# A change to a kernel

A Trainium2 kernel in raw Bass. Each change is traced through the code before it is run; then its result is given, and at the end why.

## The inputs

From the reference program:

~~~python
kernel_name = 'mk_gps_d1_gnn_r8_17e58e'
~~~

The reference program's inputs, by name, type and shape:

~~~text
x: float32 [1250, 512]
src: int32 [21250]
dst: int32 [21250]
edge_weight: float32 [21250]
L0_gnn_Wm: float32 [512, 256]
L0_gnn_bm: float32 [256]
L0_gnn_W1: float32 [512, 128]
L0_gnn_b1: float32 [128]
L0_gnn_gamma: float32 [128]
L0_gnn_beta: float32 [128]
L0_gnn_W2: float32 [128, 512]
L0_gnn_b2: float32 [512]
L0_mix_Wq: float32 [512, 512]
L0_mix_bq: float32 [512]
L0_mix_Wk: float32 [512, 512]
L0_mix_bk: float32 [512]
L0_mix_Wv: float32 [512, 512]
L0_mix_bv: float32 [512]
L0_mix_Wp: float32 [512, 512]
L0_mix_bp: float32 [512]
L0_ffn_Ws: float32 [512, 8]
L0_ffn_bs: float32 [8]
L0_ffn_W1: float32 [8, 512, 256]
L0_ffn_b1: float32 [8, 256]
L0_ffn_W2: float32 [8, 256, 512]
L0_ffn_b2: float32 [8, 512]
~~~

## The kernel

This version passes the check below. Parts that the changes do not touch are left out, as marked.

~~~python
from contextlib import ExitStack
import numpy as np
import concourse.bass as bass
import concourse.mybir as mybir
F32 = mybir.dt.float32
I32 = mybir.dt.int32
I16 = mybir.dt.int16
F16 = mybir.dt.float16
BF16 = mybir.dt.bfloat16
F32R = mybir.dt.float32r
ALU = mybir.AluOpType
ACT = mybir.ActivationFunctionType
X = mybir.AxisListType.X
N, D, NE = 1250, 512, 21250
TP, NT = 125, 10
KD = D // 128
H, DH = 8, 64
MD, GH = D // 2, D // 4
E, F = 8, 256
KF = F // 128
EC = NE // TP
CH = 128
NC = (N + E * (CH - 1)) // CH
RING = 8
PADID = 2000
W_ROW = D + 4
R_P, R_RS, R_NM = D, D + 1, D + 2
LN_EPS = 1e-5
WIN = 250
NW = N // WIN
AW = WIN + 1
NB = NT * NW
LC = 20
NL = -(-EC // LC)
NBH = NB // 2
# ... lines 36 to 49 stand in the diff
BW2 = 2 * AW
NBK = NB // 2
RESET_AT = 511
HALF = 112
# ... lines 54 to 56 left out
DT = 6
CONSTS, CW = {}, 0
for _n, _w in (("ident", 128), ("ones", 128), ("cols", WIN), ("buck", NB), ("chunks", 2), ("trash", 1),
# ... lines 60 to 63 left out
for _n, _w in (("before", 128), ("buck", 2 * NB), ("cols", WIN), ("ones", 128)):
# ... lines 65 to 79 left out
REGION = 41184
WN = 3 * D
WP = WN + MD
PAIRS = NCH // 2
# ... lines 84 to 89 stand in the diff
            return ctx.enter_context(nc.sbuf_tensor(name, shape, dt))
        def sem(name):
            return ctx.enter_context(nc.semaphore(name))
        slots = nc.dram_tensor("slots", [SLOTS, RW], F32).ap()
        x1_rows = nc.dram_tensor("x1_rows", [N, W_ROW], F32).ap()
        cst = sb("cst", [128, CW])
        hlf = sb("hlf", [128, HW], F16)
# ... lines 97 to 108 left out
        def bias(name):
# ... lines 110 to 115 left out
        before, zero_col = half("before"), half("before")[:, 0:1]
        base = (nc.sbuf_usable_end - 4 * REGION) // 32 * 32
        def place(name, col, shape, dt=F32):
            return nc.alloc_sbuf_tensor_at(name, shape, dt, offset=base + 4 * col)
# ... lines 120 to 130 left out
        wp_hi = place("wp_hi", 34264, [128, KD, D], F32R)
        wp_lo = place("wp_lo", 36312, [128, KD, D], F32R)
        qT = place("qT", 0, [128, KD, N])
        ao = k_sb
# ... lines 135 to 141 stand in the diff
        lot_tmp = place("lot_tmp", E0 + 5376, [TP, LC])
        bucket = place("bucket", E0 + 5400, [TP, NL * LC], F16)
        src_i = place("src_i", E0 + 5496, [TP, EC], I32)
        dst_i = place("dst_i", E0 + 5672, [TP, EC], I32)
        d_hi = place("d_hi", E0 + 5848, [TP, EC], I32)
        wraw = place("wraw", E0 + 6496, [TP, EC])
# ... lines 148 to 157 stand in the diff
        adj = place("adj", 0, [TP, NB * AW + SPARE * BW2])
        adjw = adj[:, 0:NB * AW].rearrange("p (t w n) -> p t w n", t=NT, w=NW)
        adjT_hi = place("adjT_hi", 13560, [TP, NT, N], F32R)
# ... lines 161 to 179 stand in the diff
        hid = place("hid", 26568, [TP, 2, 2, GH])
        hidT = place("hidT", 27080, [128, 2, WIN])
        upd = place("upd", 27584, [TP, 2, D])
        x2T = place("x2T", 28608, [128, 2, KD, TP])
# ... lines 184 to 188 left out
        row_hot = place("row_hot", 25136, [TP, NT, CH], F16)
        chunk_tag = place("chunk_tag", 25776, [TP, NT, NC], F16)
        rec_c = rec_all[:, 0:RING * W_ROW].rearrange("p (r n) -> p r n", r=RING)
        h_sb = place("h_sb", 25864, [128, 2, F])
        hT = place("hT", 26376, [128, 2, KF, CH])
        hT_hi = place("hT_hi", 26888, [128, 2, KF, CH], F32R)
        hT_lo = place("hT_lo", 27400, [128, 2, KF, CH], F32R)
# ... lines 196 to 204 left out
        top = sb("top", [TP, 4])
# ... lines 206 to 222 left out
        rs = sb("rs", [TP, NT])
        rse = sb("rse", [TP, NT])
# ... lines 225 to 245 left out
        bank = [banks[:, i, :] for i in range(8)]
# ... lines 247 to 267 left out
        ld_const, ld_half, ld_edge, ld_w, ld_bias, ld_small, ld_fold = (
            sem("ld_const"), sem("ld_half"), sem("ld_edge"), sem("ld_w"), sem("ld_bias"), sem("ld_small"),
            sem("ld_fold"))
        ld_x = [sem("ld_x0"), sem("ld_x1")]
        ld_wp, ld_w1, ld_b2, ld_bias2 = sem("ld_wp"), sem("ld_w1"), sem("ld_b2"), sem("ld_bias2")
        ld_wm = [sem(f"ld_wm{i}") for i in range(3)]
        ld_w2k = [sem(f"ld_w2k{i}") for i in range(4)]
        ld_rec = [sem(f"ld_rec{r}") for r in range(RING)]
# ... lines 276 to 283 stand in the diff
        pick_ok, lot_ok = sem("pick_ok"), sem("lot_ok")
        fold_ps, fold_hi, fold_ok = sem("fold_ps"), sem("fold_hi"), sem("fold_ok")
        w_hi_ok, w_lo_ok, xT_lo_ok, wp_hi_ok, wp_lo_ok, aoT_lo_ok = (
            sem("w_hi_ok"), sem("w_lo_ok"), sem("xT_lo_ok"), sem("wp_hi_ok"), sem("wp_lo_ok"), sem("aoT_lo_ok"))
        sum_ok, var_ok, std_ok, rstd_ok, xn_ok, xT_ps, xT_ok = (
            sem("sum_ok"), sem("var_ok"), sem("std_ok"), sem("rstd_ok"), sem("xn_ok"), sem("xT_ps"), sem("xT_ok"))
        q_ps, k_ps, v_ps, m_ps = sem("q_ps"), sem("k_ps"), sem("v_ps"), sem("m_ps")
        q_got, k_got, v_ok, m_ok = sem("q_got"), sem("k_got"), sem("v_ok"), sem("m_ok")
        top_ok, exp_ok, soft_ok, qT_ps, qT_ok, ctx_ps, ctx_ok, ctxd_zero = (
            sem("top_ok"), sem("exp_ok"), sem("soft_ok"), sem("qT_ps"), sem("qT_ok"), sem("ctx_ps"), sem("ctx_ok"),
            sem("ctxd_zero"))
        row_ps, row_ok = sem("row_ps"), sem("row_ok")
# ... lines 296 to 305 stand in the diff
        hidi_ok, comb_ok = sem("hidi_ok"), sem("comb_ok")
        hid_ps, hidc_ok, hn_ps, hvar_ok, hstd_ok, hn_ok, hT_ps, hidT_ok, upd_ps, upd_ok, relu_ok, x1_ok = (
            sem("hid_ps"), sem("hidc_ok"), sem("hn_ps"), sem("hvar_ok"), sem("hstd_ok"), sem("hn_ok"), sem("hT_ps"),
            sem("hidT_ok"), sem("upd_ps"), sem("upd_ok"), sem("relu_ok"), sem("x1_ok"))
        var2_ok, std2_ok, x2T_ps, x2T_ok, log_ps, log_ok, lexp_ok, route_ok, route_ps = (
            sem("var2_ok"), sem("std2_ok"), sem("x2T_ps"), sem("x2T_ok"), sem("log_ps"),
            sem("log_ok"), sem("lexp_ok"), sem("route_ok"), sem("route_ps"))
        fac_ok, fac_st, id_ok, exp_of = (
            sem("fac_ok"), sem("fac_st"), sem("id_ok"), sem("exp_of"))
        w2_hi_ok, w2_lo_ok, hT_hi_ok, hT_lo_ok = (
            sem("w2_hi_ok"), sem("w2_lo_ok"), sem("hT_hi_ok"), sem("hT_lo_ok"))
        xs_ok, xsT_ps, xsT_ok, h_ps, h_ok, hc_ps, gelu_ok, y_ps, y_ok, o_ok = (
            sem("xs_ok"), sem("xsT_ps"), sem("xsT_ok"), sem("h_ps"), sem("h_ok"), sem("hc_ps"), sem("gelu_ok"),
            sem("y_ps"), sem("y_ok"), sem("o_ok"))
        v_step = sem("v_step")
# ... lines 321 to 326 left out
        def ctx_copies(copy, h):
            s = slice(64 * h, 64 * h + 64)
            got = bank[7][s, 0:387].rearrange("p (k n) -> p k n", k=3)
# ... lines 330 to 335 left out
        def _(sp):
# ... lines 337 to 343 left out
            sp.wait_ge(zeros_set, 1)
            slots_v = slots.rearrange("(p a n) k -> p a (n k)", p=128, a=6)
            sp.dma_start(slots_v, zeros[:, :].unsqueeze(1).to_broadcast([128, 6, 72])).then_inc(slot_zero, 16)
# ... lines 347 to 361 left out
            sp.wait_ge(slot_st, 16 * P0)
            sp.dma_start(got[:, :, :], slots.rearrange("(p c) k -> p c k", p=128)).then_inc(ld_got, 16)
            sp.wait_ge(sort_hot, PCOLS // 2)
            sp.wait_ge(sort_act, PCOLS // 2)
# ... lines 366 to 373 left out
                split(sp, lambda a, b: x1_rows[t * TP + a:t * TP + b, 0:D], lambda a, b: rec[a:b, t, :], x1_st)
            sp.wait_ge(fac_ok, 1)
            sp.dma_start(x1_rows.rearrange("(t p) n -> p t n", p=TP)[:, :, D:W_ROW],
                         factors[:, :, :]).then_inc(fac_st, 16)
# ... lines 378 to 385 stand in the diff
                    pool.wait_ge(lot_ok, i + 1)
                for c in range(a, min(b, P0)):
                    pool.indirect_dma_start(slots, bass.IndirectOffsetOnAxis(ap=row_i[:, c:c + 1], axis=0),
                                            record[:, c, :], None).then_inc(slot_st, 16)
# ... lines 390 to 411 left out
        def _(pe):
            pe.wait_ge(ld_const, 16)
            pe.wait_ge(ld_half, 16)
            pe.wait_ge(top_col, 1)
            pe.transpose(bank[3][0:1, 0:TP], top[:, 0:1], ident[0:TP, 0:TP]).then_inc(top_row, 1)
# ... lines 417 to 423 left out
            pe.wait_ge(top_col, 2)
            pe.matmul(bank[4][0:TP, 0:1], ones[0:1, 0:TP], top[0:1, 2:3], start=True, stop=True).then_inc(top_row, 1)
# ... lines 426 to 429 left out
            pe.wait_ge(top_sb, 1)
# ... lines 431 to 478 left out
            def context(t):
# ... lines 480 to 488 left out
                for k in range(KD):
                    kk = k_sb[:, r, k * 128:(k + 1) * 128]
                    first, last = t == 0 and k == 0, t == NT - 1
                    mm = pe.matmul(ctx_at(k), kk, v_sb[:, r, k, :], start=first or (t == 0 and k == 3), stop=last,
                                   skip_group_check=True)
# ... lines 494 to 563 left out
            pe.wait_ge(mix_ok, NT)
            pe.wait_ge(col_ok, 1)
            for n in range(PCOLS // 2):
                pe.wait_ge(sort_hot, n + 1)
# ... lines 568 to 577 stand in the diff
                pe.matmul(bank[IDLE_IN][:, 0:WIN], ident, const("cols"), start=True, stop=True)
            in_at = [pe.alloc_register(f"in_at{i}") for i in range(BATCH)]
            new_at = [pe.alloc_register(f"new_at{i}") for i in range(HB)]
            def read_in(c):
                h = 0 if c + BATCH <= TP else 1
                n = min(BATCH, NCH - c)
                pe.load(in_at[0:n], at_i[h:h + 1, c - h * HALF:c - h * HALF + n])
            def read_new(p):
                n = min(HB, PAIRS - p)
                pe.load(new_at[0:n], at_i[2:3, p:p + n])
            read_new(0)
            for p in range(PAIRS):
# ... lines 590 to 595 left out
                if p >= 3:
                    pe.wait_ge(win_ok, p - 2)
                pe.matmul(flat_banks[:, bass.ds(at_new, 1)], before, zero_col, start=True, stop=False,
                          skip_group_check=True)
# ... lines 600 to 607 stand in the diff
                        mm = pe.matmul(flat_banks[:, bass.ds(at_in, AW)], s_hot[:, n % DB, i, q, :, j],
                                       d_hot[:, n % DB, q, :, j], start=False, stop=(i == WT - 1), skip_group_check=True)
                mm.then_inc(chunk_ps, 1)
            def adj_turn(t, part_):
# ... lines 612 to 619 left out
            def inward(t):
                for w in range(NW):
                    mm = pe.matmul(hid_at(w), msg[:, t, GH:MD], adjw[:, t, w, 0:WIN], start=(t == 0),
                                   stop=(t == NT - 1), skip_group_check=True)
# ... lines 624 to 626 left out
            pe.wait_ge(win_ok, PAIRS)
# ... lines 628 to 683 left out
            def both(step, w):
# ... lines 685 to 773 left out
        def _(dve):
            steps = [0]
            def own_step(ins):
                ins.then_inc(v_step, 1)
                steps[0] += 1
                dve.wait_ge(v_step, steps[0])
# ... lines 780 to 783 left out
            own_step(dve.tensor_scalar(d_hi[:, :], d_hi[:, :], 18, None, ALU.logical_shift_right))
            dve.scalar_tensor_tensor(bucket[:, 0:EC], s_hi[:, :], float(NW), d_hi[:, :], ALU.mult, ALU.add)
            dve.memset(bucket[:, EC:NL * LC], -1.0)
            dve.wait_ge(ld_w, 32)
            own_step(dve.tensor_reduce(top[:, 0:1], wraw[:, :], X, ALU.max))
            dve.engine_nop().then_inc(top_col, 1)
            dve.wait_ge(ld_half, 16)
            for i, b in enumerate(MARKED):
                a = MARKED[i - 1] if i else 0
                for n in range(a, b):
                    shape = [TP, NB, LC // 2, 2]
                    last = dve.tensor_tensor(hot[:, n, :, :].rearrange("p b (c j) -> p b c j", j=2),
                                             bucket[:, n * LC:n * LC + LC].rearrange("p (c j) -> p c j", j=2).unsqueeze(1)
                                             .to_broadcast(shape),
                                             half("buck")[0:TP, :].rearrange("p (b j) -> p b j", j=2).unsqueeze(2)
                                             .to_broadcast(shape), ALU.is_equal)
                last.then_inc(hot_ok, 1)
                if i == 0:
# ... lines 802 to 809 stand in the diff
            dve.tensor_reduce(upto[:, :].rearrange("p (a b) -> p a b", a=2),
                              banks[:, 1:3, 0:NBH * LC].rearrange("p a (b c) -> p a b c", c=LC), X, ALU.add).then_inc(count_ok, 1)
            dve.memset(prs[:, 2, :], 0.0)
            dve.wait_ge(top_row, 2)
            dve.tensor_copy(top[:, 3:4], bank[4][0:TP, 0:1]).then_inc(top_sb, 1)
            dve.wait_ge(total_ps, 1)
            own_step(dve.tensor_scalar(pr_i[:, 0, :], bank[3][0:TP, 256:256 + NB], float(CH - 1), None, ALU.add))
            own_step(dve.tensor_scalar(pr_i[:, 1, :], pr_i[:, 0, :], CH.bit_length() - 1, None,
# ... lines 818 to 820 left out
            own_step(dve.tensor_tensor(prs[:, 2, :], prs[:, 1, :], prs[:, 0, :], ALU.subtract))
            dve.wait_ge(count_ok, 1)
            own_step(dve.scalar_tensor_tensor(level[:, :], prs[:, 2, :], float(CH), upto[0:TP, :], ALU.mult, ALU.add))
            def pick(i):
# ... lines 825 to 837 left out
                with nc.allow_low_precision(reason="whole numbers up to SLOTS, one of them not zero"):
# ... lines 839 to 841 left out
                own_step(dve.tensor_scalar(slot_i[:, a:b], slot_i[:, a:b], 1.0, None, ALU.subtract))
            def finish_lot(i):
                a, b = LOTS[i]
                own_step(dve.tensor_scalar(s_hi[:, a:b], slot_i[:, a:b], CH.bit_length() - 1, None,
                                           ALU.logical_shift_right))
                own_step(dve.tensor_scalar(lot_tmp[:, 0:b - a], s_hi[:, a:b], -float(SLOTS - 1), None, ALU.mult))
                dve.scalar_tensor_tensor(row_i[:, a:b], slot_i[:, a:b], float(NCH), lot_tmp[:, 0:b - a], ALU.mult,
# ... lines 849 to 863 stand in the diff
                return dve.bn_stats(stat[:, t, :], rec[:, t, 0:D])
            pick(0)
            finish_lot(0)
            for t in range(DT):
                last = norm_stats(t)
            own_step(last)
            def chunk_tables():
                own_step(dve.tensor_copy(pr_i[:, 0, :], prs[:, 1, :]))
                dve.tensor_scalar(pr_i[:, 1, 0:NBK], pr_i[:, 0, 1:NB:2], 1, None, ALU.logical_shift_right)
                own_step(dve.tensor_scalar(pr_i[:, 1, NBK:NB], pr_i[:, 0, 1:NB:2], 1, None, ALU.subtract))
                own_step(dve.tensor_scalar(pr_i[:, 1, NBK:NB], pr_i[:, 1, NBK:NB], 1, None, ALU.logical_shift_right))
                own_step(dve.tensor_copy(prs[:, 2, :], pr_i[:, 1, :]))
                ends = prs[:, 1:2, :].to_broadcast([TP, 2, NB])
                chunks = const("chunks")[0:TP, :].unsqueeze(2).to_broadcast([TP, 2, NB])
                pair = const("chunks")[0:TP, 0:1].to_broadcast([TP, NB])
# ... lines 879 to 905 left out
            def low_part(i):
                dve.wait_ge(w_hi_ok, i + 1)
                a = i * D
                dve.tensor_tensor(w_lo[:, :, a:a + D], w_raw[:, :, a:a + D], w_hi[:, :, a:a + D],
                                  ALU.subtract).then_inc(w_lo_ok, 1)
            dve.wait_ge(fold_ps, 1)
            dve.tensor_copy(bias("m"), bank[4][0:TP, 0:MD]).then_inc(fold_ok, 1)
            dve.wait_ge(std_ok, 1)
            own_step(dve.reciprocal(rstd[:, :], std[:, :]))
            dve.scalar_tensor_tensor(nmr[:, :], mv[:, :, 0], -1.0, rstd[:, :], ALU.mult, ALU.mult).then_inc(rstd_ok, 1)
            low_part(0)
            def xT_split(t):
                dve.wait_ge(xT_ok, t + 1)
                dve.tensor_tensor(xT_lo[:, t % 2, :, :], bank[0][:, 0:KD * TP].rearrange("p (k n) -> p k n", k=KD),
                                  xT_hi[:, t % 2, :, :], ALU.subtract).then_inc(xT_lo_ok, 1)
# ... lines 921 to 923 left out
            for i in range(2):
                dve.wait_ge(fold_hi, i + 1)
                dve.tensor_tensor(w_lo[:, 2 * i:2 * i + 2, WN:WP], bank[(5, 7)[i]][:, :].rearrange("p (k n) -> p k n", k=2),
                                  w_hi[:, 2 * i:2 * i + 2, WN:WP], ALU.subtract).then_inc(fold_ok, 1)
            own_step(dve.memset(v_sb[:, :, :, 128:129], 1.0))
            dve.wait_ge(ld_bias, 16)
            for t in range(NT):
# ... lines 931 to 957 left out
                dve.tensor_tensor(msg[:, t, :], bank[6][0:TP, 0:MD], bias("m"), ALU.add).then_inc(m_ok, 1)
                dve.wait_ge(exp_ok, 2 * t + 2)
                own_step(dve.reciprocal(hrec[:, :, :], hsum[:, :, :]))
                for i in range(2):
                    last = dve.tensor_tensor(heads[i], heads[i], hrec[:, i, :].unsqueeze(2).to_broadcast([TP, H, DH]),
                                             ALU.mult)
                last.then_inc(soft_ok, 1)
            dve.wait_ge(wp_hi_ok, 1)
            for k in range(KD):
                dve.tensor_tensor(wp_lo[:, k, :], wp_raw[:, k, :], wp_hi[:, k, :], ALU.subtract).then_inc(wp_lo_ok, 1)
# ... lines 968 to 972 left out
            def aoT_split(t):
                dve.wait_ge(aoT_ok, t + 1)
                dve.tensor_tensor(xT_lo[:, t % 2, :, :], bank[5 + t % 2][:, 0:KD * TP].rearrange("p (k n) -> p k n", k=KD),
                                  xT_hi[:, t % 2, :, :], ALU.subtract).then_inc(aoT_lo_ok, 1)
            def attend(t):
# ... lines 978 to 980 left out
                for hf in range(2):
                    last = dve.reciprocal(rden[:, hf, :, :], num_at(t, hf)[:, :, 128:130])
                own_step(last)
                for hf in range(2):
                    last = dve.tensor_tensor(
# ... lines 986 to 988 left out
                last.then_inc(num_used, 1)
# ... lines 990 to 996 left out
            def sort_places(n):
                if n == 0:
                    dve.wait_ge(m_ps, NT)
                    dve.wait_ge(col_ok, 1)
                if n >= 2:
                    dve.wait_ge(sort_hot, n - 1)
                    dve.wait_ge(sort_act, n - 1)
                dve.tensor_tensor(row_one[:, n % 2, :, :], col_2[0:TP, 0:CH, :], of_pair(at_2[:, 0, :], n, CH),
                                  ALU.is_equal).then_inc(sort_one, 1)
                if n >= RS:
                    dve.wait_ge(sort_ps, n - RS + 1)
                dve.tensor_tensor(chunk_1h[:, n % RS, :, :], col_2[0:TP, 0:NCH, :], of_pair(at_2[:, 1, :], n, NCH), ALU.is_equal)
            def sort_parts(n):
                shape = [TP, VD, CH, 2]
                dve.wait_ge(sort_one, n + 1)
                dve.tensor_tensor(row_1h[:, n % RS, 0:VD, :, :], row_one[:, n % 2, :, :].unsqueeze(1).to_broadcast(shape),
                                  sort_v[:, 0:VD, 2 * n:2 * n + 2].unsqueeze(2).to_broadcast(shape), ALU.mult).then_inc(sort_hot, 1)
            for t in range(NT):
                attend(t)
                if t == 0:
                    dve.wait_ge(row_ps, 1)
                    dve.wait_ge(ld_bias2, 16)
# ... lines 1019 to 1081 stand in the diff
            def turn_copy(n):
                t, part_ = n // 3, n % 3
                lo, hi = (0, 4, 8)[part_], (4, 8, 10)[part_]
                dve.wait_ge(turn_a, n + 1)
                dve.tensor_tensor(adjT_lo[t // 2][:, lo:hi, t % 2 * TP:(t % 2 + 1) * TP],
                                  turn_at(n)[0:TP, 0:(hi - lo) * TP].rearrange("p (j n) -> p j n", j=hi - lo),
                                  adjT_hi[:, lo:hi, t * TP:(t + 1) * TP], ALU.subtract).then_inc(turn_v, 1)
            def scale_in(t):
                a = msg[:, t:t + 2, GH:MD]
                dve.tensor_tensor(a, a, rinv[:, t:t + 2].unsqueeze(2).to_broadcast([TP, 2, GH]), ALU.mult).then_inc(in_ok, 1)
# ... lines 1092 to 1094 left out
            for t in range(NT):
# ... lines 1096 to 1099 left out
                if t == 5:
                    dve.wait_ge(out_split, 1)
                    dve.tensor_tensor(out_lo[:, :, 0:GH], msg[:, :, 0:GH], out_hi[:, :, :], ALU.subtract).then_inc(out_split, 1)
                last = dve.tensor_tensor(rec[:, t, :], rec[:, t, :], bias("p"), ALU.add)
            own_step(last)
            def hid_var(w):
                dve.wait_ge(hn_ps, w + 1)
                for i in range(2):
                    t = 2 * w + i
                    last = dve.tensor_scalar(comb[:, w % 2, i, :], bank[0][0:TP, (2 + i) * GH:(3 + i) * GH], rinv[:, t:t + 1], None,
# ... lines 1110 to 1114 left out
                for i in range(2):
                    last = dve.bn_stats(stat[:, 2 * w + i, :], comb[:, w % 2, i, :])
                own_step(last)
                for i in range(2):
                    last = dve.bn_aggr(mv[:, 2 * w + i, :], stat[:, 2 * w + i, :])
                last.then_inc(hvar_ok, 1)
            def hid_norm(w):
# ... lines 1122 to 1125 left out
                for i in range(2):
                    t = 2 * w + i
                    last = dve.tensor_scalar(hid[:, w % 2, i, :], comb[:, w % 2, i, :], mv[:, t, 0:1],
                                             rstd[:, t:t + 1], ALU.subtract, ALU.mult)
                last.then_inc(hn_ok, 1)
            def upd_bias(t):
# ... lines 1132 to 1134 left out
                dve.tensor_tensor(upd[:, t % 2, :], upd_at(t), bias("g2"), ALU.add).then_inc(upd_ok, 1)
# ... lines 1136 to 1181 left out
            dve.tensor_tensor(oh16[:, :, :], prefer, over_e(best[:, :]), ALU.is_equal).then_inc(route_ok, 1)
# ... lines 1183 to 1201 left out
            shape = [TP, NT, CH // 2, 2]
# ... lines 1203 to 1207 left out
            dve.tensor_tensor(chunk_tag[:, :, :], chunk_hot[:, :, :],
                              const("tag")[0:TP, :].unsqueeze(2).to_broadcast([TP, NT, NC]), ALU.mult).then_inc(route_ok, 1)
# ... lines 1210 to 1212 left out
            dve.tensor_scalar(own_i[:, :], ownf[:, :], float(E - 1), None, ALU.min).then_inc(exp_of, 1)
            dve.wait_ge(route_ps, 2)
            own_step(dve.tensor_scalar(idf[:, :], bank[6][:, 0:NC], -1.0, float(PADID), ALU.mult, ALU.add))
            dve.tensor_scalar(get_i[:, :], idf[:, :], float(N - 1), None, ALU.min).then_inc(id_ok, 1)
# ... lines 1217 to 1222 left out
            def finish(c):
# ... lines 1224 to 1230 left out
                dve.scalar_tensor_tensor(o_sb[:, c % 2, :], y_sb[:, c % 2, :],
                                         rec_c[:, c % RING, R_P:R_P + 1], rec_c[:, c % RING, 0:D], ALU.mult, ALU.add).then_inc(o_ok, 1)
            def hT_split(c):
                dve.wait_ge(hT_hi_ok, c + 1)
                dve.tensor_tensor(hT_lo[:, c % 2, :, :], hT[:, c % 2, :, :], hT_hi[:, c % 2, :, :],
                                  ALU.subtract).then_inc(hT_lo_ok, 1)
# ... lines 1237 to 1244 left out
                    h_copy(c + 1)
                dve.wait_ge(ld_rec[c % RING], 16 * (c // RING + 1))
                finish(c)
        @block.scalar
# ... lines 1249 to 1256 stand in the diff
            last.then_inc(sum_ok, 1)
            act.wait_ge(sum_ok, 2)
            act.activation(mv[:, DT:NT, 0], x_sum[:, 0, :], ACT.Copy, scale=1.0 / D)
            act.activation(x_sum[:, 1, :], x_sum[:, 0, :], ACT.Copy, scale=-1.0 / D).then_inc(sum_ok, 1)
            act.wait_ge(sum_ok, 3)
            for t in range(DT, NT):
                last = act.activation(q_sb[:, t - DT, :], rec[:, t, 0:D], ACT.Square, bias=x_sum[:, 1, t - DT:t - DT + 1],
                                      accum_out=x_sum[:, 2, t - DT:t - DT + 1])
            last.then_inc(sum_ok, 1)
            act.wait_ge(sum_ok, 4)
            act.activation(mv[:, DT:NT, 1], x_sum[:, 2, :], ACT.Copy, scale=1.0 / D).then_inc(var_ok, 1)
            def high_part(i):
                act.wait_ge(ld_wm[i], 16)
                a = i * D
                act.activation(w_hi[:, :, a:a + D], w_raw[:, :, a:a + D], ACT.Copy).then_inc(w_hi_ok, 1)
            high_part(0)
            act.wait_ge(var_ok, DT + 1)
            act.activation(std[:, :], mv[:, :, 1], ACT.Sqrt, bias=const("eps")[0:TP, :]).then_inc(std_ok, 1)
            act.wait_ge(rstd_ok, 1)
            def norm(t):
                if t >= 2:
                    act.wait_ge(xT_ps, t - 1)
                act.activation(xn[:, t % 2, :], rec[:, t, 0:D], ACT.Identity, bias=nmr[:, t:t + 1],
                               scale=rstd[:, t:t + 1]).then_inc(xn_ok, 1)
            norm(0)
            def x_copy(t):
# ... lines 1283 to 1285 left out
                act.activation(xT_hi[:, t % 2, :, :],
                               bank[0][:, 0:KD * TP].rearrange("p (k n) -> p k n", k=KD), ACT.Copy).then_inc(xT_ok, 1)
            def q_copy(t):
# ... lines 1289 to 1291 left out
                act.activation(qT[:, :, t * TP:(t + 1) * TP],
                               bank[1][:, 0:KD * TP].rearrange("p (k n) -> p k n", k=KD), ACT.Copy).then_inc(qT_ok, 1)
# ... lines 1294 to 1297 left out
            for i in range(2):
                act.wait_ge(fold_ps, i + 2)
                act.activation(w_hi[:, 2 * i:2 * i + 2, WN:WP], bank[(5, 7)[i]][:, :].rearrange("p (k n) -> p k n", k=2),
                               ACT.Copy).then_inc(fold_hi, 1)
            for t in range(NT):
                if t + 1 < NT:
                    x_copy(t + 1)
                for i, a in enumerate((q_sb[:, t, :], k_sb[:, t % 2, :])):
                    act.wait_ge(top_ok, 2 * t + i + 1)
                    for h in range(H):
                        ah = a[:, h * DH:(h + 1) * DH]
                        last = act.activation(ah, ah, ACT.Exp, bias=hmax[:, i, h:h + 1], accum_out=hsum[:, i, h:h + 1])
                    last.then_inc(exp_ok, 1)
                    if i == 0 and t + 2 < NT:
                        norm(t + 2)
                if t == NT - 2:
                    act.wait_ge(ld_wp, 32)
                    act.wait_ge(pick_ok, 5)
                    act.activation(wp_hi[:, :, :], wp_raw[:, :, :], ACT.Copy).then_inc(wp_hi_ok, 1)
# ... lines 1317 to 1319 left out
                act.activation(v_sb[:, t % 2, :, 0:128], bank[5][0:TP, :].rearrange("p (k n) -> p k n", k=KD),
                               ACT.Copy).then_inc(v_ok, 1)
# ... lines 1322 to 1326 left out
            ctx_copies(lambda dst, src: act.activation(dst, src, ACT.Copy), 1).then_inc(ctx_ok, 1)
            act.wait_ge(m_ps, NT)
            act.activation(col_2[:, :, :], half("cols").unsqueeze(2).to_broadcast([128, WIN, 2]), ACT.Copy).then_inc(col_ok, 1)
            def act_parts(n):
                act.wait_ge(sort_one, n + 1)
# ... lines 1332 to 1340 stand in the diff
                if t >= 2:
                    act.wait_ge(mix_ps, t - 1)
# ... lines 1343 to 1378 stand in the diff
                    read_at(from_at, 4, p)
                out_at = act.snap(from_at[p if p < HB // 2 else (p - HB // 2) % HB], min_val=512 * WB0, max_val=512 * IDLE_OUT)
                w = act.snap(to_win[p % HB], min_val=0, max_val=TRASH + (SPARE - 1) * BW2)
                act.wait_ge(chunk_ps, p + 1)
                if p >= SPARE:
                    act.wait_ge(win_ok, p - SPARE + 1)
                act.activation(adj[:, bass.ds(w, BW2)], flat_banks[0:TP, bass.ds(out_at, BW2)], ACT.Copy
                               ).then_inc(win_ok, 1)
            def turn_copy(n):
# ... lines 1388 to 1390 left out
                act.activation(adjT_hi[:, lo:hi, t * TP:(t + 1) * TP],
                               turn_at(n)[0:TP, 0:(hi - lo) * TP].rearrange("p (j n) -> p j n", j=hi - lo),
                               ACT.Copy).then_inc(turn_a, 1)
            for t in range(NT):
                for n in range(3 * t, 3 * t + 3):
                    turn_copy(n)
                if t == 4:
                    act.activation(out_hi[:, :, :], msg[:, :, 0:GH], ACT.Copy).then_inc(out_split, 1)
# ... lines 1399 to 1402 left out
            def hid_copy(w):
# ... lines 1404 to 1408 left out
                act.activation(hido[:, w % 2, :], hid_to(w), ACT.Copy).then_inc(hidc_ok, 1)
            def hid_std(w):
                act.wait_ge(hvar_ok, w + 1)
                act.activation(std[:, 2 * w:2 * w + 2], mv[:, 2 * w:2 * w + 2, 1], ACT.Sqrt,
                               bias=const("eps")[0:TP, :]).then_inc(hstd_ok, 1)
            def hid_relu(w):
# ... lines 1415 to 1417 left out
                act.activation(hidT[:, w % 2, :], bank[1][:, 0:WIN], ACT.Relu, bias=little("beta"),
                               scale=little("gamma")).then_inc(hidT_ok, 1)
            def relu(t):
                act.wait_ge(upd_ok, t + 1)
                act.activation(upd[:, t % 2, :], upd[:, t % 2, :], ACT.Relu, scale=valid[:, t:t + 1]).then_inc(relu_ok, 1)
            def x2_copy(t):
# ... lines 1424 to 1426 left out
                act.activation(x2T[:, t % 2, :, :],
                               x2_at(t)[:, 0:KD * TP].rearrange("p (k n) -> p k n", k=KD), ACT.Copy).then_inc(x2T_ok, 1)
            def w2_high(i):
                act.wait_ge(ld_w2k[i], 16)
                act.activation(piece(w2_hi, i), piece(w2_raw, i), ACT.Copy).then_inc(w2_hi_ok, 1)
            act.wait_ge(ld_small, 16)
            def both(step, w):
# ... lines 1434 to 1464 left out
            def xs_norm(c):
# ... lines 1466 to 1468 left out
                act.activation(xs[:, c % 2, :], rec_c[:, c % RING, 0:D], ACT.Identity, bias=rec_c[:, c % RING, R_NM:R_NM + 1],
                               scale=rec_c[:, c % RING, R_RS:R_RS + 1]).then_inc(xs_ok, 1)
# ... lines 1471 to 1476 left out
            def gelu(c):
# ... lines 1478 to 1481 left out
                for f in range(KF):
                    b1 = little("b1").rearrange("p (f e) -> p f e", f=KF)
                    act.activation(hT[:, c % 2, f, :], bank[2][:, f * CH:(f + 1) * CH], ACT.Gelu,
                                   bias=b1[:, f, bass.ds(e, 1)]).then_inc(gelu_ok, 1)
# ... lines 1486 to 1563 left out
~~~

## The check

Each version is built for the chip and then run in the instruction-level simulator with its race detector on. The run must end, and the outputs must be finite and agree with the reference within bounds. A version can fail by a data race, a semaphore race, a deadlock, NaN or inf, wrong values, a read of memory that it has not written, or a refusal by the build. The simulator fills memory that was never written with NaN and refuses most reads of bytes that still belong to an earlier tile. The race detector takes semaphore waits and drains, with what follows from them, as order. Queue order serves between TensorE's matmuls and transposes, except in the row-tile case below; on another engine it does not order a compute instruction's write after an earlier compute instruction's read, whatever the distance. It also counts as data races, when nothing orders them, two engines on one PSUM bank and 32-partition quadrant, reads included; two matmuls from different row tiles of one tiling mode into one bank and quadrant; and two Pool instructions in which different Q7 cores both read or both write the same 16 partitions, the cores being counted from each operand's start partition. A wait on an engine's compute instruction covers its earlier compute instructions. Most reads of SBUF or PSUM bytes last written under another tensor's name are refused, padding included.

## Change 1, to the kernel above

~~~diff
--- before.py
+++ after.py
@@ -36,14 +36,14 @@
 NCH = (NE + NB * (CH - 1)) // CH + 1
 SLOTS = NCH * CH
 RW = 2
-PCOLS = 52
-EARLY = 6
+PCOLS = 58
 P0 = EC - PCOLS
-RS, VT, VD = 6, 5, 3
+RS, VT, VD = 7, 4, 3
 DIV = 1049
 BATCH = 16
 HB = BATCH // 2
-WT = 3
+WT = 2
+E_UP, E_LEAST, E_ANY = 2.0 ** 15, 2.0 ** -24, 2.0 ** 100
 PB, DB = 4, 4
 WB0, WBANKS, IDLE_IN, IDLE_OUT = 2, 4, 6, 7
 TRASH, SPARE = NB * AW, 4
@@ -84,6 +84,10 @@
 BATCHES = [(i, i + PB) for i in range(0, PAIRS - PB, PB)] + [(PAIRS - PB, PAIRS - 2), (PAIRS - 2, PAIRS)]
 LOTS = [(i * LC, min(i * LC + LC, EC)) for i in range(NL)]
 MARKED = (3, 6, 8, 9)
+PLACED = {1: 0, 3: 1, 4: 2, 6: 3, 7: 4, 9: 5}
+PARTED = {2: 0, 3: 1, 5: 2, 6: 3, 8: 4}
+SCALED = {2: 0, 4: 1, 5: 2, 7: 3, 8: 4}
+EARLY = len(PLACED)
 def build(nc, x, edge_src, edge_dst, edge_w, consts, halves, biases, small, fold, wqkv, wp, bvt, w1f, w2f, b2f, out):
     with ExitStack() as ctx:
         def sb(name, shape, dt=F32):
@@ -135,7 +139,7 @@
         E0 = 34264
         hot = place("hot", E0, [TP, NL, NB, LC], F16)
         record = place("record", E0 + 4504, [TP, EC, RW])
-        record_b = record[:, :, :].bitcast(BF16)
+        record_h = record[:, :, :].bitcast(F16)
         s_hi = place("s_hi", E0 + 4848, [TP, EC], I32)
         slot_i = place("slot_i", E0 + 5024, [TP, EC], I32)
         row_i = place("row_i", E0 + 5200, [TP, EC], I32)
@@ -148,10 +152,11 @@
         run = place("run", E0 + 5496, [TP, NB, LC], I16)
         slot_p = place("slot_p", 31704, [TP, NB, LC], I16)
         of_b = place("of_b", 31200, [TP, 4, 2, NB])
-        at_2 = place("at_2", E0 + 5496, [TP, 2, PCOLS], BF16)
-        sort_v = place("sort_v", E0 + 5560, [TP, VD + 1, PCOLS], BF16)
-        sort_r = place("sort_r", E0 + 5664, [TP, PCOLS])
-        sort_f = place("sort_f", E0 + 5720, [TP, VT - VD, PCOLS])
+        w_least = place("w_least", E0 + 6020, [TP, EC])
+        w_up = place("w_up", E0 + 6196, [TP, EC])
+        at_2 = place("at_2", E0 + 5496, [TP, 2, PCOLS], F16)
+        sort_v = place("sort_v", E0 + 5568, [TP, VT, PCOLS], F16)
+        sort_f = place("sort_f", E0 + 5712, [TP, PCOLS])
         upto = place("upto", E0 + 6672, [128, NB])
         level = place("level", E0 + 6728, [TP, NB])
         zeros = place("zeros", E0 + 6784, [128, 72])
@@ -161,19 +166,17 @@
         adjT_lo = [place(f"adjT_lo{w}", c, [TP, NT, WIN], F32R) for w, c in enumerate((32216, 0, 2512, 5024, 7536))]
         out_hi = place("out_hi", 34720, [TP, NT, GH], F32R)
         out_lo = place("out_lo", 29656, [TP, NT, MD], F32R)
-        col_2 = place("col_2", 14560, [128, WIN, 2], BF16)
-        chunk_1h = place("chunk_1h", 14816, [TP, RS, NCH, 2], BF16)
-        row_one = place("row_one", 16112, [TP, 2, CH, 2], BF16)
-        row_1h = place("row_1h", 16368, [TP, RS, VT, CH, 2], BF16)
+        col_2 = place("col_2", 14560, [128, WIN, 2], F16)
+        chunk_1h = place("chunk_1h", 14816, [TP, RS, NCH, 2], F16)
+        row_one = place("row_one", 16328, [TP, 2, CH, 2], F16)
+        row_1h = place("row_1h", 16584, [TP, RS, VT, CH, 2], F16)
         got = place("got", 32216, [128, NCH, RW])
-        got_b = got[:, :, :].bitcast(BF16)
-        table = place("table", 32648, [128, NCH])
-        rest = place("rest", 33512, [128, NCH])
-        parts = place("parts", 33728, [128, 2 + WT, NCH], BF16)
-        low_f = place("low_f", 34272, [128, NCH])
-        d_hot = place("d_hot", 16064, [128, DB, PB, AW, 2], BF16)
-        s_one = place("s_one", 20088, [128, 2, PB, CH, 2], BF16)
-        s_hot = place("s_hot", 21112, [128, DB, WT, PB, CH, 2], BF16)
+        got_h = got[:, :, :].bitcast(F16)
+        keys = place("keys", 33728, [128, 2, NCH], F16)
+        parts = place("parts", 33944, [128, PAIRS // PB, WT, 2 * PB], F16)
+        d_hot = place("d_hot", 16064, [128, DB, PB, AW, 2], F16)
+        s_one = place("s_one", 20088, [128, 2, PB, CH, 2], F16)
+        s_hot = place("s_hot", 21112, [128, DB, WT, PB, CH, 2], F16)
         hidc = place("hidc", 26064, [128, 2, WIN])
         hido = place("hido", 40664, [128, 2, WIN])
         comb = place("comb", 36008, [TP, 2, 2, GH])
@@ -276,8 +279,9 @@
         ld_got = sem("ld_got")
         slot_zero, slot_st, x1_st = sem("slot_zero"), sem("slot_st"), sem("x1_st")
         out_st = [sem("out_st0"), sem("out_st1")]
-        zeros_set, top_col, top_row, top_sb, w_exp = (
-            sem("zeros_set"), sem("top_col"), sem("top_row"), sem("top_sb"), sem("w_exp"))
+        zeros_set, top_col, top_row, top_sb, w_exp, w_up_ok, w_hi16, w_lo16 = (
+            sem("zeros_set"), sem("top_col"), sem("top_row"), sem("top_sb"), sem("w_exp"), sem("w_up_ok"),
+            sem("w_hi16"), sem("w_lo16"))
         hot_ok, count_ps, count_ok, total_ps, own_ok, own_ps, at_ok = (
             sem("hot_ok"), sem("count_ps"), sem("count_ok"), sem("total_ps"), sem("own_ok"),
             sem("own_ps"), sem("at_ok"))
@@ -296,10 +300,9 @@
         num_ps, num_used, ao_ok, aoT_ps, aoT_ok, mix_ps, mix_ok = (
             sem("num_ps"), sem("num_used"), sem("ao_ok"), sem("aoT_ps"), sem("aoT_ok"), sem("mix_ps"), sem("mix_ok"))
         sort_one, sort_act = sem("sort_one"), sem("sort_act")
-        key_ok, sort_hot, sort_ps, table_ok, part_ok, rest_ok, col_ok, one_ok, batch_ok, chunk_ps, win_ok = (
-            sem("key_ok"), sem("sort_hot"), sem("sort_ps"), sem("table_ok"), sem("part_ok"), sem("rest_ok"),
-            sem("col_ok"), sem("one_ok"), sem("batch_ok"), sem("chunk_ps"), sem("win_ok"))
-        act_hot, low_ok = sem("act_hot"), sem("low_ok")
+        key_ok, sort_hot, sort_ps, part_ok, col_ok, one_ok, batch_ok, chunk_ps, win_ok = (
+            sem("key_ok"), sem("sort_hot"), sem("sort_ps"), sem("part_ok"), sem("col_ok"), sem("one_ok"),
+            sem("batch_ok"), sem("chunk_ps"), sem("win_ok"))
         rinv_ok, in_ok, in_ps, turn_ps, turn_a, turn_v, out_split = (
             sem("rinv_ok"), sem("in_ok"), sem("in_ps"), sem("turn_ps"), sem("turn_a"), sem("turn_v"),
             sem("out_split"))
@@ -378,8 +381,14 @@
         @block.gpsimd
         def _(pool):
             pool.memset(zeros[:, :], 0.0).then_inc(zeros_set, 1)
+            pool.wait_ge(w_exp, 1)
+            pool.tensor_scalar(w_least[:, :], wraw[:, :], E_ANY, E_LEAST, ALU.mult, ALU.min).then_inc(w_up_ok, 1)
+            pool.wait_ge(w_up_ok, 1)
+            pool.scalar_tensor_tensor(w_up[:, :], wraw[:, :], E_UP, w_least[:, :], ALU.mult, ALU.max).then_inc(w_up_ok, 1)
+            pool.wait_ge(w_hi16, 1)
+            pool.tensor_tensor(record_h[:, :, 3], w_up[:, :], record_h[:, :, 2], ALU.subtract).then_inc(w_lo16, 1)
+            pool.wait_ge(w_lo16, 1)
             pool.wait_ge(slot_zero, 16)
-            pool.wait_ge(w_exp, 1)
             pool.wait_ge(key_ok, 2)
             for i, (a, b) in enumerate(LOTS):
                 if a < P0:
@@ -568,10 +577,9 @@
                 pe.wait_ge(sort_act, n + 1)
                 for j in range(2):
                     for v in range(VT):
-                        to = bank[1][:, v * NCH:(v + 1) * NCH] if v < 2 else bank[0][:, 0:NCH]
-                        mm = pe.matmul(to, row_1h[:, n % RS, v, :, j], chunk_1h[:, n % RS, :, j],
-                                       start=(n == 0 and j == 0 and v in (0, 2)),
-                                       stop=(n == PCOLS // 2 - 1 and j == 1 and v in (0, 1, VT - 1)), skip_group_check=True)
+                        mm = pe.matmul(bank[1 - v // 2][:, v % 2 * NCH:(v % 2 + 1) * NCH], row_1h[:, n % RS, v, :, j],
+                                       chunk_1h[:, n % RS, :, j], start=(n == 0 and j == 0 and v % 2 == 0),
+                                       stop=(n == PCOLS // 2 - 1 and j == 1), skip_group_check=True)
                 mm.then_inc(sort_ps, 1)
             pe.wait_ge(slot_st, 16 * P0)
             for _ in range(RUN_UP):
@@ -600,8 +608,6 @@
                 n, q = batch_of(p)
                 if p == BATCHES[n][0]:
                     pe.wait_ge(batch_ok, n + 1)
-                if q == PB - 1 and n >= 1:
-                    pe.wait_ge(act_hot, n)
                 for j in range(2):
                     at_in = pe.snap(in_at[(2 * p + j) % BATCH], min_val=512 * WB0, max_val=512 * (WB0 + WBANKS - 1) + AW)
                     for i in range(WT):
@@ -802,8 +808,8 @@
                     dve.wait_ge(top_row, 1)
                     own_step(dve.tensor_reduce(top[0:1, 1:2], bank[3][0:1, 0:TP], X, ALU.max))
                     dve.tensor_scalar(top[0:1, 2:3], top[0:1, 1:2], 0.0, -1.0, ALU.max, ALU.mult).then_inc(top_col, 1)
-            dve.scalar_tensor_tensor(record_b[:, :, 0], s_hi[:, :], -float(TP), src_i[:, :], ALU.mult, ALU.add).then_inc(key_ok, 1)
-            dve.scalar_tensor_tensor(record_b[:, :, 1], d_hi[:, :], -float(WIN), dst_i[:, :], ALU.mult, ALU.add).then_inc(key_ok, 1)
+            dve.scalar_tensor_tensor(record_h[:, :, 0], s_hi[:, :], -float(TP), src_i[:, :], ALU.mult, ALU.add).then_inc(key_ok, 1)
+            dve.scalar_tensor_tensor(record_h[:, :, 1], d_hi[:, :], -float(WIN), dst_i[:, :], ALU.mult, ALU.add).then_inc(key_ok, 1)
             dve.wait_ge(key_ok, 2)
             dve.memset(run[:, :, :], 0.0)
             dve.wait_ge(count_ps, 1)
@@ -849,15 +855,11 @@
                                          ALU.add).then_inc(lot_ok, 1)
             def sort_values():
                 dve.wait_ge(lot_ok, len(LOTS))
-                dve.wait_ge(w_exp, 1)
+                dve.wait_ge(w_lo16, 1)
                 dve.tensor_copy(at_2[:, 1, :], s_hi[:, P0:EC])
                 dve.scalar_tensor_tensor(at_2[:, 0, :], s_hi[:, P0:EC], -float(CH), slot_i[:, P0:EC], ALU.mult, ALU.add)
-                dve.tensor_copy(sort_v[:, 0:2, :], record_b[:, P0:EC, 0:2].rearrange("p c k -> p k c"))
-                own_step(dve.tensor_copy(sort_v[:, 2, :], record[:, P0:EC, 1]))
-                own_step(dve.tensor_tensor(sort_r[:, :], record[:, P0:EC, 1], sort_v[:, 2, :], ALU.subtract))
-                own_step(dve.tensor_copy(sort_v[:, 3, :], sort_r[:, :]))
-                dve.tensor_copy(sort_f[:, 0, :], sort_v[:, 3, :])
-                own_step(dve.tensor_tensor(sort_f[:, 1, :], sort_r[:, :], sort_v[:, 3, :], ALU.subtract))
+                dve.tensor_copy(sort_v[:, :, :], record_h[:, P0:EC, :].rearrange("p c k -> p k c"))
+                own_step(dve.tensor_copy(sort_f[:, :], record_h[:, P0:EC, VD]))
             def norm_stats(t):
                 if t % 5 == 0:
                     dve.wait_ge(ld_x[t // 5], 32)
@@ -1019,63 +1021,63 @@
                     dve.tensor_tensor(bias("p"), bias("p"), bank[6][0:TP, :], ALU.add).then_inc(row_ok, 1)
                 if t >= 1:
                     aoT_split(t - 1)
-                    if t % 2 == 1:
-                        sort_places(t // 2)
-                    else:
-                        sort_parts(t // 2 - 1)
+                    if t in PLACED:
+                        sort_places(PLACED[t])
+                    if t in PARTED:
+                        sort_parts(PARTED[t])
                 if t >= 2:
                     mix_add(t - 2)
             aoT_split(NT - 1)
-            sort_parts(4)
+            sort_parts(EARLY - 1)
             dve.wait_ge(num_ps, NT)
             dve.wait_ge(m_ps, NT)
             mix_add(NT - 2)
-            sort_places(5)
-            sort_parts(5)
+            sort_places(EARLY)
+            sort_parts(EARLY)
             mix_add(NT - 1)
-            for n in range(EARLY, PCOLS // 2):
+            for n in range(EARLY + 1, PCOLS // 2):
                 sort_places(n)
                 sort_parts(n)
             dve.wait_ge(sort_ps, PCOLS // 2)
             dve.memset(d_hot[:, :, :, WIN, :], 1.0)
             dve.wait_ge(ld_got, 16)
-            for k in range(2):
-                dve.tensor_tensor(parts[:, k, :], got_b[:, :, k], bank[1][:, k * NCH:(k + 1) * NCH], ALU.add)
-            dve.tensor_tensor(table[:, :], got[:, :, 1], bank[0][:, 0:NCH], ALU.add).then_inc(table_ok, 1)
-            dve.wait_ge(table_ok, 1)
+            dve.tensor_tensor(keys[:, :, :], got_h[:, :, 0:2].rearrange("p c k -> p k c"),
+                              bank[1][:, 0:2 * NCH].rearrange("p (k c) -> p k c", k=2), ALU.add).then_inc(part_ok, 1)
+            dve.tensor_tensor(parts[:, :, :, :].rearrange("p n i m -> p i n m"),
+                              got_h[:, :, 2:4].rearrange("p (n m) k -> p k n m", m=2 * PB),
+                              bank[0][:, 0:2 * NCH].rearrange("p (k n m) -> p k n m", k=2, m=2 * PB),
+                              ALU.add).then_inc(part_ok, 1)
+            dve.wait_ge(part_ok, 1)
             dve.wait_ge(col_ok, 1)
             for n, (p0, p1) in enumerate(BATCHES):
                 k, r = p1 - p0, n % DB
-                def values(i):
-                    return parts[:, i, 2 * p0:2 * p1].rearrange("p (a j) -> p a j", j=2).unsqueeze(2)
+                def of_keys(i):
+                    return keys[:, i, 2 * p0:2 * p1].rearrange("p (a j) -> p a j", j=2).unsqueeze(2)
                 if n >= 2:
                     dve.wait_ge(batch_ok, n - 1)
-                if n >= 3:
-                    dve.wait_ge(act_hot, min(n - 2, len(BATCHES) - 3))
                 dve.tensor_tensor(s_one[:, n % 2, 0:k, :, :], col_2[:, 0:CH, :].unsqueeze(1).to_broadcast([128, k, CH, 2]),
-                                  values(0).to_broadcast([128, k, CH, 2]), ALU.is_equal).then_inc(one_ok, 1)
-                if n == 0:
-                    dve.wait_ge(part_ok, 1)
-                    dve.tensor_tensor(rest[:, :], table[:, :], parts[:, 2, :], ALU.subtract).then_inc(rest_ok, 1)
+                                  of_keys(0).to_broadcast([128, k, CH, 2]), ALU.is_equal).then_inc(one_ok, 1)
                 if n >= DB:
                     dve.wait_ge(chunk_ps, BATCHES[n - DB][1])
                 dve.tensor_tensor(d_hot[:, r, 0:k, 0:WIN, :], col_2[:, :, :].unsqueeze(1).to_broadcast([128, k, WIN, 2]),
-                                  values(1).to_broadcast([128, k, WIN, 2]), ALU.is_equal)
+                                  of_keys(1).to_broadcast([128, k, WIN, 2]), ALU.is_equal)
                 if n == 0:
                     dve.wait_ge(part_ok, 2)
-                    dve.wait_ge(rest_ok, 1)
-                    own_step(dve.tensor_tensor(parts[:, 4, :], rest[:, :], parts[:, 3, :], ALU.subtract))
                 dve.wait_ge(one_ok, n + 1)
-                for i in range(WT):
-                    m = k - 1 if i == WT - 1 and k == PB and n >= 1 else k
-                    last = dve.tensor_tensor(s_hot[:, r, i, 0:m, :, :], s_one[:, n % 2, 0:m, :, :],
-                                             values(2 + i)[:, 0:m, :, :].to_broadcast([128, m, CH, 2]), ALU.mult)
+                both = parts[:, p0 // PB, :, :].rearrange("p i (a j) -> p i a j", j=2)
+                if k == PB:
+                    shape = [128, WT, PB, CH, 2]
+                    last = dve.tensor_tensor(s_hot[:, r, :, :, :, :], s_one[:, n % 2, :, :, :].unsqueeze(1).to_broadcast(shape),
+                                             both.unsqueeze(3).to_broadcast(shape), ALU.mult)
+                else:
+                    a = p0 % PB
+                    for i in range(WT):
+                        last = dve.tensor_tensor(s_hot[:, r, i, 0:k, :, :], s_one[:, n % 2, 0:k, :, :],
+                                                 both[:, i, a:a + k, :].unsqueeze(2).to_broadcast([128, k, CH, 2]), ALU.mult)
                 last.then_inc(batch_ok, 1)
-                if n == 0:
-                    dve.tensor_tensor(low_f[:, :], rest[:, :], parts[:, 3, :], ALU.subtract).then_inc(low_ok, 1)
             dve.wait_ge(win_ok, PAIRS)
             own_step(dve.tensor_reduce(rs[:, :], adjw[:, :, :, WIN], X, ALU.add))
-            own_step(dve.tensor_scalar(rse[:, :], rs[:, :], 1e-6, None, ALU.add))
+            own_step(dve.tensor_scalar(rse[:, :], rs[:, :], 1e-6 * E_UP, None, ALU.add))
             dve.reciprocal(rinv[:, :], rse[:, :]).then_inc(rinv_ok, 1)
             dve.tensor_scalar(valid[:, :], rs[:, :], 0.0, None, ALU.is_gt)
             dve.wait_ge(rinv_ok, 1)
@@ -1249,8 +1251,10 @@
         def _(act):
             act.wait_ge(ld_w, 32)
             act.wait_ge(top_sb, 1)
-            act.activation(record[:, :, 1], wraw[:, :], ACT.Exp, bias=top[:, 3:4]).then_inc(w_exp, 1)
+            act.activation(wraw[:, :], wraw[:, :], ACT.Exp, bias=top[:, 3:4]).then_inc(w_exp, 1)
             act.activation(std[:, 0:1], const("eps")[0:TP, :], ACT.Sqrt).then_inc(sum_ok, 1)
+            act.wait_ge(w_up_ok, 2)
+            act.activation(record_h[:, :, 2], w_up[:, :], ACT.Copy).then_inc(w_hi16, 1)
             act.wait_ge(ld_x[1], 32)
             for t in range(DT, NT):
                 last = act.activation(q_sb[:, t, :], rec[:, t, 0:D], ACT.Copy, accum_out=x_sum[:, 0, t - DT:t - DT + 1])
@@ -1332,9 +1336,8 @@
                 if n >= RS:
                     act.wait_ge(sort_ps, n - RS + 1)
                 for j in range(2):
-                    for v in range(VD, VT):
-                        last = act.activation(row_1h[:, n % RS, v, :, j], row_one[:, n % 2, :, j], ACT.Copy,
-                                              scale=sort_f[:, v - VD, 2 * n + j:2 * n + j + 1])
+                    last = act.activation(row_1h[:, n % RS, VD, :, j], row_one[:, n % 2, :, j], ACT.Copy,
+                                          scale=sort_f[:, 2 * n + j:2 * n + j + 1])
                 last.then_inc(sort_act, 1)
             for t in range(NT):
                 act.wait_ge(aoT_ps, t + 1)
@@ -1343,36 +1346,19 @@
                 act.activation(xT_hi[:, t % 2, :, :],
                                bank[5 + t % 2][:, 0:KD * TP].rearrange("p (k n) -> p k n", k=KD),
                                ACT.Copy).then_inc(aoT_ok, 1)
-                if t >= 2 and t % 2 == 0:
-                    act_parts(t // 2 - 1)
-            for n in range(NT // 2 - 1, PCOLS // 2):
+                if t in SCALED:
+                    act_parts(SCALED[t])
+            for n in range(len(SCALED), PCOLS // 2):
                 act_parts(n)
             act.wait_ge(at_ok, 1)
-            act.wait_ge(table_ok, 1)
-            act.activation(parts[:, 2, :], table[:, :], ACT.Copy).then_inc(part_ok, 1)
-            act.wait_ge(rest_ok, 1)
-            act.activation(parts[:, 3, :], rest[:, :], ACT.Copy).then_inc(part_ok, 1)
             act.wait_ge(mix_ok, NT)
             from_at = [act.alloc_register(f"from_at{i}") for i in range(HB)]
             to_win = [act.alloc_register(f"to_win{i}") for i in range(HB)]
             def read_at(regs, row, p):
                 n = min(HB, PAIRS - p)
                 act.load(regs[0:n], at_i[row:row + 1, p:p + n])
-            def low_hot(n):
-                c = 2 * BATCHES[n][1] - 2
-                act.wait_ge(one_ok, n + 1)
-                if n >= DB:
-                    act.wait_ge(chunk_ps, BATCHES[n - DB][1])
-                for j in range(2):
-                    last = act.activation(s_hot[:, n % DB, WT - 1, PB - 1, :, j], s_one[:, n % 2, PB - 1, :, j], ACT.Copy,
-                                          scale=low_f[:, c + j:c + j + 1])
-                last.then_inc(act_hot, 1)
             read_at(from_at, 4, 0)
             for p in range(PAIRS):
-                if p == 2:
-                    act.wait_ge(low_ok, 1)
-                if p % PB == 2 and p + PB < PAIRS - PB:
-                    low_hot(p // PB + 1)
                 if p % HB == 0:
                     read_at(to_win, 6, p)
                 if p % HB == HB // 2:
~~~

### Trace

1. The hunks, in order.
   - Constants: PCOLS 52 to 58, RS 6 to 7, VT 5 to 4, VD 3, WT 3 to 2, and E_UP, E_LEAST, E_ANY.
   - PLACED, PARTED, SCALED schedule the early sort steps; EARLY becomes 6 again.
   - `record_h` replaces `record_b` (F16).
   - Placements: `w_least`, `w_up`, `at_2`, `sort_v`, `sort_f`, `chunk_1h`, `row_one`, `row_1h`, `got_h`, `keys`, `parts`, `s_hot`.
   - Semaphores: `w_up_ok`, `w_hi16`, `w_lo16` added; table_ok, rest_ok, act_hot, low_ok dropped.
   - Pool: computes the scaled weight and its low half.
   - PE: sort outputs in banks 1 and 0; act_hot wait gone.
   - DVE: key writes, `sort_values`, schedule, `keys`/`parts`, batches, `rse`.
   - Act: Exp in place on `wraw`, high half, single scaled part, `low_hot` removed.

2. Sizes, in 4-byte columns. NCH = 27600//128 + 1 = 216 and PAIRS = 108. `chunk_1h` is 7·216·2·2 bytes = 1512, so 14816 to 16328, where `row_one` starts (256, to 16584). `row_1h` is 7·4·256·2 bytes = 3584, ending at 20168; the old one ended at 20208. `s_hot` is 4096, 21112 to 25208, below its old end. `keys` fills 33728 to 33944, `parts` 33944 to 34160, inside the old `parts`. `at_2` ends at E0+5554, `sort_v` runs 5568 to 5684, `sort_f` 5712 to 5770. `w_least` runs 6020 to 6190 and `w_up` 6196 to 6366, between `d_hi` (end 6018) and `wraw` (6496). Lines 120 to 130 could place another tensor over these columns; the printed lines show none live there then.

3. Weight chain. Is in-place Exp on `wraw` a race with DVE's maximum? `own_step` waits for that reduce before `top_col`, and Act waits `top_sb`, which follows. Pool waits `w_exp`, writes `w_least`, waits `w_up_ok` 1, writes `w_up` (2). Act waits 2, writes `record_h[:, :, 2]`; Pool waits `w_hi16`, writes `[.., 3]`, waits `w_lo16`. Every cross-engine read has a wait. There is no cycle: Act needs only Pool's first two steps, Pool only `w_exp` and `w_hi16`.

4. Are the operands legal there? All are SBUF, which Pool may touch. Whether the builder takes `scalar_tensor_tensor` on Pool, the Trainium skill does not say; nothing printed forbids it. All operands start at partition 0, so each core keeps its own partitions.

5. Values. Does F16 lose too much? Exp is at most 1, so `w_up` is at most 32768, below F16's largest value. High plus low carries about 22 bits. A tiny positive weight is lifted to at most 2^-24, so `valid` stays positive, and `wraw`·2^100 stays finite. Keys up to 249 and chunk numbers up to 215 are exact in F16. The adjacency is now 2^15 larger, and so is the guard, `1e-6 * E_UP`. `rinv` multiplies both `comb` and the incoming half of `msg`, so the scale cancels in both directions.

6. Who reads `record_h`? `sort_values` waits `lot_ok` and `w_lo16`; halves 0 and 1 are DVE's own, behind `dve.wait_ge(key_ok, 2)`. Pool waits `w_lo16` and `key_ok` before the indirect DMAs. P0 = 112 lies in lot 5 (100 to 120), as 118 did. The final `own_step` covers the `at_2` and `sort_v` copies before DVE uses them.

7. Early schedule, by hand. DVE: t=1 places 0; t=2 parts 0; t=3 places and parts 1; t=4 places 2, needing sort_hot 1 and sort_act 1. Act does part 0 at t=2 after aoT 2, which needs only attend(2) and mix(0). t=6 places 3 and needs sort_act 2, from Act t=4, whose sort_one 2 came at DVE t=3. t=7 places 4: sort_act 3 from Act t=5. t=9 places 5: sort_act 4 from Act t=7, whose sort_one 4 came at t=6. After the loop, places 6 needs sort_hot 5 (t=8) and sort_act 5 (Act t=8, sort_one 5 from t=7). `aoT_split(9)` needs Act's t=9 copy, after its t=8 part. No cycle in the printed waits.

8. Does RS = 7 block before PE starts sorting? PE waits `mix_ok` NT first. n = 0 to 6 need no `sort_ps`; n = 7 waits `sort_ps` 1, and it is issued after `mix_add(NT - 1)`. At the end n = 28 waits 22. Closed.

9. PE sort banks. v = 0, 1 go to bank 1 at 0 and 216; v = 2, 3 to bank 0. `start` is set for v = 0 and v = 2 at n = j = 0. The Trainium skill's PSUM page says `first_mm` clears the bank's bits and a later matmul overwrites where clear, so v = 1 and 3 begin correctly. 432 columns fit a bank.

10. Merge. `keys` reads `got_h` and bank 1; `parts` reads bank 0: one PSUM tensor each. The `parts` output has three free dims, (i, n, m) = (2, 27, 8). Both increments of `part_ok` come from DVE in order, `wait 1` covers keys, and `wait 2` precedes the first use of `parts`.

11. The 5-D multiply. `shape = [128, WT, PB, CH, 2]` has four free dims: is it too many? The output is one contiguous run of 2048. `s_one` broadcast collapses to a repeat of 2 over 1024. `both.unsqueeze(3)` has steps 8, 2, 0, 1 with counts 2, 4, 128, 2; 8 = 4·2, so the first two collapse to 8 by 2, leaving three. `sort_parts` already uses three. Only a builder that does not merge dims would refuse it; that cannot be read off the page.

12. Batches. `BATCHES` is 26 fours, then (104,106) and (106,108). p0//4 is 26 for both tails, with a = 0 and 2; chunk 2p sits at [p//4, :, 2p%8]. Reuse: `s_hot` and `d_hot` slots wait `chunk_ps` of n-4, `s_one` waits `batch_ok` n-1. With Act no longer writing `s_hot`, `batch_ok` covers every PE operand, so dropping `act_hot` leaves no gap. Act's `adj` writes still follow `chunk_ps`. `adjT_lo[0]` over `got`, `keys`, `parts` follows `win_ok`.

13. Weighing. No printed wait is missing, and the scale is consistent. The remaining risk is a build refusal of the four-free-dim multiply or the Pool three-operand form, or an unseen tensor under `w_up`. The riskiest new access is DVE's first read of `parts`, closed by `dve.wait_ge(part_ok, 2)`. The forecast is that it passes.

Verdict before the run: it passes the check (chance of passing: 73 in 100).

### Result

The version was refused by the build.

~~~text
AssertionError: SBUF tensor w_least_77 offset=225744 not aligned to 32
  line 1547, in kernel: build(nc, out=out, **args)
  line 155, in build: w_least = place("w_least", E0 + 6020, [TP, EC])
  line 123, in place: return nc.alloc_sbuf_tensor_at(name, shape, dt, offset=base + 4 * col)
~~~

## Trying a fix

The message refuses `w_least` because its byte offset, 225744, is not a multiple of 32. `place` adds `4 * col` to a `base` rounded down to 32 bytes, so every column must be a multiple of 8. `E0` is 34264 = 8 · 4283, but 6020 leaves 4, and 225744 leaves 16 bytes over 32. The added `w_least` line sets this off. The next line has the same slip: 6196 also leaves 4, so `w_up` would be refused next. The other placements printed in the change are multiples of 8. A repair can use two aligned areas of 170 columns between the end of `d_hi` at E0 + 6018 and `wraw` at E0 + 6496. Rounding both columns up does this; rounding 6020 down to 6016 would run into `d_hi`.

~~~diff
--- before.py
+++ after.py
@@ -153,6 +153,6 @@
         slot_p = place("slot_p", 31704, [TP, NB, LC], I16)
         of_b = place("of_b", 31200, [TP, 4, 2, NB])
-        w_least = place("w_least", E0 + 6020, [TP, EC])
-        w_up = place("w_up", E0 + 6196, [TP, EC])
+        w_least = place("w_least", E0 + 6024, [TP, EC])
+        w_up = place("w_up", E0 + 6200, [TP, EC])
         at_2 = place("at_2", E0 + 5496, [TP, 2, PCOLS], F16)
         sort_v = place("sort_v", E0 + 5568, [TP, VT, PCOLS], F16)
~~~

Columns 6024 and 6200 are 8 · 753 and 8 · 775. With rows padded from 170 to 176 columns, `d_hi` ends at 6024, `w_least` at 6200 and `w_up` at 6376, clear of `wraw` at 6496. No size or wait changes. The build stopped before the rest was tried: the Pool `scalar_tensor_tensor`, the multiply with four free dims and an unseen tensor under the new columns remain risks. A pass is still more likely than not. Chance of passing: 68 in 100.

The patched version was refused by the build.

~~~text
ValueError: I-209: Engine Pool is invalid for TensorScalarPtr instruction. Must be DVE. A scalar_tensor_tensor runs only on the Vector engine (DVE), and the compiler refuses the program. Use nc.vector.scalar_tensor_tensor
  line 1547, in kernel: build(nc, out=out, **args)
  line 381, in build: @block.gpsimd
  line 387, in _: pool.scalar_tensor_tensor(w_up[:, :], wraw[:, :], E_UP, w_least[:, :], ALU.mult, ALU.max).then_inc(w_up_ok, 1)
~~~

### A second try, on top of the first

The alignment fault is gone; the build now reaches a second fault that it hid. The message refuses the Pool `scalar_tensor_tensor` into `w_up` with I-209, since that form runs only on the Vector engine. The change's line asks for `wraw` · `E_UP`, then the larger of that and `w_least`. The `tensor_scalar` two lines above was passed. The other printed `scalar_tensor_tensor` calls are on `dve`. A repair must leave `w_up` scaled and never below 2^-24 for a positive weight, with `w_up_ok` reaching 2. Moving the line to DVE would add a Pool wait to DVE's sequence. Two Pool instructions suffice: scale into `w_up`, then add `w_least`. The sum keeps zero at zero and tiny positives at least at their floor, and adds at most 2^-24.

~~~diff
--- before.py
+++ after.py
@@ -383,7 +383,8 @@
             pool.memset(zeros[:, :], 0.0).then_inc(zeros_set, 1)
             pool.wait_ge(w_exp, 1)
-            pool.tensor_scalar(w_least[:, :], wraw[:, :], E_ANY, E_LEAST, ALU.mult, ALU.min).then_inc(w_up_ok, 1)
+            pool.tensor_scalar(w_least[:, :], wraw[:, :], E_ANY, E_LEAST, ALU.mult, ALU.min)
+            pool.tensor_scalar(w_up[:, :], wraw[:, :], E_UP, None, ALU.mult).then_inc(w_up_ok, 1)
             pool.wait_ge(w_up_ok, 1)
-            pool.scalar_tensor_tensor(w_up[:, :], wraw[:, :], E_UP, w_least[:, :], ALU.mult, ALU.max).then_inc(w_up_ok, 1)
+            pool.tensor_tensor(w_up[:, :], w_up[:, :], w_least[:, :], ALU.add).then_inc(w_up_ok, 1)
             pool.wait_ge(w_hi16, 1)
             pool.tensor_tensor(record_h[:, :, 3], w_up[:, :], record_h[:, :, 2], ALU.subtract).then_inc(w_lo16, 1)
~~~

The wait for `w_up_ok` at 1 covers both Pool scalings, so the add reads finished operands, and Act still waits for 2. The largest sum rounds to 32768, inside F16, and an extra 2^-24 is small beside the guard of about 0.033. All operands start at partition 0. Open risks are the mixed-dtype Pool subtract, the multiply with four free dims and an unseen tensor under the new columns; a pass remains more likely than not. Chance of passing: 70 in 100.

The patched version passed the check.

The run confirms both repairs together, though not on a chip; no run tested the add alone. They cure both refusals. The patch gives up the exact larger-of-two: positive weights gain up to 2^-24. Try 2's "never below 2^-24 for a positive weight" is false: `E_ANY` is 2^100, so `w_least` is smaller for a weight below 2^-124. No printed line needs the same mending.

## Why change 1 failed

The deciding rule is that a hand-placed SBUF tensor, as `place` calls the allocator here, must start at a multiple of 32 bytes. `base` is rounded, but `place` passes its column through unchecked, so each caller must choose a column divisible by 8. Before the change the two weight tensors did not exist, and the exponential was written straight into `record`, whose column keeps to the rule.

The second rule is that an instruction form must exist on the engine that issues it. `scalar_tensor_tensor` runs only on the Vector engine. Before the change, Pool's printed part had a memset and the indirect DMAs but no such call. The Pool `tensor_scalar` and `tensor_tensor` of the patched version are accepted.

On a chip. The build refuses this version, so no program exists and nothing reaches a chip.

The trace in hindsight. Step 2 went wrong. It wrote "`w_least` runs 6020 to 6190 and `w_up` 6196 to 6366" and tested only overlap. It assumed that any free column was a legal start.

The printed code gave the clue. `base` is rounded to 32 bytes, and the printed placements nearby sit on columns divisible by 8, such as `upto` at 6672. Tensors of 170 columns are spaced by 176, as `src_i` at 5496 and `dst_i` at 5672. Step 13 repeated the omission: its list of remaining risks names two build refusals and an unseen tensor, but not the alignment of a start.

Step 4 raised the question that decides the second fault, whether Pool takes `scalar_tensor_tensor`, and step 13 kept it as a risk. The first try's run settled it with a refusal. A form that is not known to exist on an engine is better written with simpler ones.

Step 11's multiply with four free dims was a risk too. The patched version keeps it and passes, so the build takes it. The sizes that step 2 gives for `chunk_1h` and `row_1h` hold.

Step 5 also went too far, though neither refusal turned on it. It wrote "so `valid` stays positive", but for a positive weight below 2^-125 `w_least` is below 2^-25, and so is `w_up`. Half of F16's smallest positive value is 2^-25, so both F16 halves round to zero. A row with only such weights would not be marked in `valid`, in the patched version too.

To carry over. When a change adds or moves a tensor placed by hand at a column offset, check that the start in bytes meets the allocator's 32-byte alignment (here, a column divisible by 8) as well as that the range is free. When it gives an engine new work, check that each instruction form exists on that engine, since the first refusal hides the next.
